# A change to a kernel

A Trainium2 kernel in raw Bass. Each change is traced through the code before it is run; then its result is given, and at the end why.

## The inputs

The reference program's inputs, by name, type and shape:

~~~text
L0_attn_x: float32 [4, 1024, 128]
L0_attn_ln1_w: float32 [128]
L0_attn_ln2_w: float32 [128]
L0_attn_w_in: float32 [256, 128]
L0_attn_w_gate: float32 [256, 128]
L0_attn_a_param: float32 [256]
L0_attn_w_a: float32 [256, 256]
L0_attn_w_out: float32 [128, 256]
L0_attn_w_mlp_gate: float32 [512, 128]
L0_attn_w_mlp_up: float32 [512, 128]
L0_attn_w_mlp_down: float32 [128, 512]
L0_ffn_gate_w: float32 [128, 8]
L0_ffn_Wg: float32 [8, 128, 352]
L0_ffn_Wu: float32 [8, 128, 352]
L0_ffn_Wd: float32 [8, 352, 128]
L0_ffn_Sg: float32 [128, 176]
L0_ffn_Su: float32 [128, 176]
L0_ffn_Sd: float32 [176, 128]
~~~

## The kernel

This version passes the check below. Parts that the changes do not touch are left out, as marked.

~~~python
from contextlib import ExitStack
import concourse.bass as bass
from concourse import mybir
F32 = mybir.dt.float32
F32R = mybir.dt.float32r
I32 = mybir.dt.int32
ALU = mybir.AluOpType
ACT = mybir.ActivationFunctionType
AX = mybir.AxisListType
P = 128
def gated_recurrent_moe_kernel(
    nc: bass.Bass,
# ... lines 13 to 31 left out
):
    BATCH, T, H = x.shape
    REC = w_in.shape[0]
    INTER = w_mlp_gate.shape[0]
    E, _, I = Wg.shape
    IS = Sg.shape[1]
    TOK = BATCH * T
    NT = TOK // P
    BT = 4
    BLK = BT * P
    NB = TOK // BLK
    RC = REC // P
    IC = INTER // P
# ... lines 45 to 52 left out
    ROOM = 2 * NT * E + TILES * E + NT * (P + 6)
# ... lines 54 to 56 left out
    slots = nc.dram_tensor("slots", (SLOTS, P), F32, kind="Internal").ap()
    moved = nc.dram_tensor("moved", (SLOTS, P), F32, kind="Internal").ap()
    with ExitStack() as ctx:
        def sb(name, shape, dt=F32):
            return ctx.enter_context(nc.sbuf_tensor(name, shape, dt))
        def sem(name):
            return ctx.enter_context(nc.semaphore(name))
        pair = [ctx.enter_context(nc.psum_tensor(f"pair{i}", [P, 2, 512], F32)) for i in range(3)]
        turned = ctx.enter_context(nc.psum_tensor("turned", [P, 512], F32))
        bytok = ctx.enter_context(nc.psum_tensor("bytok", [P, 512], F32))
        xn = sb("xn", [P, NT, P])
        ident = sb("ident", [P, P])
# ... lines 69 to 72 left out
        raw_router = sb("raw_router", [P, E])
        ln1 = sb("ln1", [P, 1])
        ln2 = sb("ln2", [P, 1])
        ap_sb = sb("ap_sb", [P, RC])
        ap_half = sb("ap_half", [P, RC])
        NREC = 3 * RC
        w_hi = sb("w_hi", [P, NREC + 2 * IC, P], F32R)
        w_lo = sb("w_lo", [P, NREC + 2 * IC, P], F32R)
        wout_t = sb("wout_t", [P, RC, P])
        wdown_t = sb("wdown_t", [P, IC, P])
# ... lines 83 to 89 stand in the diff
        mv = sb("mv", [P, NT, 2])
        std = sb("std", [P, NT])
        rstd = sb("rstd", [P, NT])
        msq = sb("msq", [P, NT])
        rms1 = sb("rms1", [P, NT])
        r1 = sb("r1", [P, NT])
        part_hi = sb("part_hi", [P, BLK], F32R)
        part_lo = sb("part_lo", [P, BLK], F32R)
# ... lines 98 to 108 left out
        tiles = sb("tiles", [P, E])
# ... lines 110 to 115 left out
        h_tok = sb("h_tok", [P, BT, P])
        hT_hi = sb("hT_hi", [P, BLK], F32R)
        hT_lo = sb("hT_lo", [P, BLK], F32R)
# ... lines 119 to 127 left out
        decay = sb("decay", [P, RC, BLK])
        state = sb("state", [P, RC, BLK])
# ... lines 130 to 137 left out
        ssq = sb("ssq", [P, BT])
        rms2 = sb("rms2", [P, BT])
        r2 = sb("r2", [P, BT])
        h2_tok = sb("h2_tok", [P, BT, P])
# ... lines 142 to 147 stand in the diff
        actT = rec_room[:, 0 : 2 * EC * P].rearrange("p (k d) -> p k d", k=2)
        silu_e = rec_room[:, 2 * RC * BLK : 2 * RC * BLK + 2 * I].rearrange("p (k d) -> p k d", k=2)
        y_tile = state[:, :, :].rearrange("p a b -> p (a b)")[:, 0 : 4 * P].rearrange("p (k d) -> p k d", d=P)
        act_e = sb("act_e", [P, 2, EC * P])
# ... lines 152 to 156 left out
        def carve(base, at, shape):
            size = 1
            for n in shape[1:]:
                size *= n
            flat = base[:, at[0] : at[0] + size]
            at[0] += size
            assert at[0] <= base.shape[1]
            if len(shape) == 2:
                return flat
            if len(shape) == 3:
                return flat.rearrange("p (a b) -> p a b", b=shape[2])
            assert len(shape) == 5
            return flat.rearrange("p (a b c d) -> p a b c d", b=shape[2], c=shape[3], d=shape[4])
        rec_raw = [0]
        raw_rec = carve(rec_room, rec_raw, [P, 2 * RC, P])
        raw_a = carve(rec_room, rec_raw, [P, RC, REC])
        raw_out = carve(rec_room, rec_raw, [P, REC])
        raw_down = carve(rec_room, rec_raw, [P, INTER])
        wa_t = carve(rec_room, rec_raw, [P, RC, REC])
        act_raw = [0]
        raw_mlp = carve(act_room, act_raw, [P, 2 * IC, P])
        raw_shared = carve(act_room, act_raw, [P, 2, SC * P])
        scaled = carve(act_room, act_raw, [P, NREC + 2 * IC, P])
        room = sb("room", [P, ROOM])
        early = [0]
        rank_of = carve(room, early, [P, NT, E])
        tile_no = carve(room, early, [P, TILES, E])
        restart = carve(room, early, [P, E, NT])
# ... lines 185 to 191 stand in the diff
        scratch = carve(room, routing, [P, NT, E])
        chosen = carve(room, routing, [P, E, NT])
        ranked = carve(room, routing, [P, 2, E * NT])
        ranks = ranked[:, 0, :].rearrange("p (e t) -> p e t", t=NT)
        count = ranked[:, 1, :].rearrange("p (e t) -> p e t", t=NT)
        steps = carve(room, routing, [P, E, NT])
        offset = carve(room, routing, [P, E, NT])
        slot = carve(room, routing, [P, E, NT])
        passed = carve(room, routing, [P, TILES, E])
# ... lines 201 to 206 stand in the diff
        up_loaded = sem("up_loaded")
        down_loaded = sem("down_loaded")
        zeroed = sem("zeroed")
# ... lines 210 to 216 left out
        rms1_done = sem("rms1_done")
        xn_done = sem("xn_done")
        ranks_taken = sem("ranks_taken")
        normal_done = sem("normal_done")
        x_tok_done = sem("x_tok_done")
        rstd_done = sem("rstd_done")
        wT_done = sem("wT_done")
        wT_taken = sem("wT_taken")
        waT_done = sem("waT_done")
        scaled_done = sem("scaled_done")
# ... lines 227 to 233 stand in the diff
        feed_done = sem("feed_done")
        scan_done = sem("scan_done")
        carry_done = sem("carry_done")
        r2_done = sem("r2_done")
        half_done = sem("half_done")
        product_done = sem("product_done")
        last_product_done = sem("last_product_done")
# ... lines 241 to 246 stand in the diff
        logits_taken = sem("logits_taken")
        route_step = sem("route_step")
        gap_done = sem("gap_done")
# ... lines 250 to 255 left out
        h_done = sem("h_done")
        hT_done = sem("hT_done")
        hT_hi_done = sem("hT_hi_done")
# ... lines 259 to 295 left out
        gathered = [sem(f"gathered{f}") for f in range(NB)]
# ... lines 297 to 301 left out
        GROUPS = [(0, 2 * RC), (2 * RC, NREC), (NREC, NREC + IC), (NREC + IC, NREC + 2 * IC)]
        PAIRS = 3 + SC + IC
        assert PAIRS % 3 == 0
# ... lines 305 to 328 stand in the diff
            sp.dma_start(sd_sb[:, 0, :], Sd[0:P, :]).then_inc(shared_loaded, 16)
            sp.dma_start(sd_sb[0 : IS - P, 1, :], Sd[P:IS, :]).then_inc(shared_loaded, 16)
            sp.dma_start(raw_up[:, :, 0:I], Wg.rearrange("e h i -> h e i")).then_inc(up_loaded, 16)
            sp.dma_start(raw_up[:, :, I:], Wu.rearrange("e h i -> h e i")).then_inc(up_loaded, 16)
# ... lines 333 to 337 left out
            sp.wait_ge(zeros_ready, 1)
            flat = slots.rearrange("(p n) d -> p (n d)", p=P)
            for c in range(0, SLOTS, ZW):
                n = min(ZW, SLOTS - c)
                sp.dma_start(flat[:, c : c + n], zeros[:, 0:n]).then_inc(zeroed, 16)
            sp.wait_ge(experts_known, 1)
            sp.dma_start(x_back[:, :, :], xt).then_inc(x_again, 16)
            def load_tile(i, j):
                sp.dma_start(x_tile[:, j % 4, :], slots[bass.ds((i * 4 + j) * P, P), :]).then_inc(
                    tile_loaded[j % 4], 16
                )
            def store_tile(i, j):
                sp.wait_ge(e_out_done, i * 4 + (j + 4))
                sp.dma_start(moved[bass.ds((i * 4 + j) * P, P), :], y_tile[:, j % 4, :]).then_inc(
                    tile_stored[j % 4], 16
                )
            sp.wait_ge(scattered, 16 * 2 * NT)
            sp.wait_ge(sh_out_done, HALF)
            for j in range(4):
                load_tile(0, j)
            for j in range(4):
                sp.wait_ge(eT_done, j + 1)
                load_tile(1, j)
            with sp.Fori(2, TILES // 4) as i:
                for j in range(4):
                    sp.wait_ge(eT_done, i * 4 + (j - 3))
                    load_tile(i, j)
                    store_tile(i - 2, j)
            for t in range(TILES - TILES % 4, TILES):
                sp.wait_ge(eT_done, t - 3)
# ... lines 368 to 370 left out
            def store(f):
                sp.wait_ge(gated_done, f + 1)
                sp.dma_start(ot[:, bass.ds(f * BT, BT), :], got[0][:, bass.ds(f * BT, BT), :]).then_inc(out_stored, 16)
            with sp.Fori(0, NB) as f:
                store(f)
            sp.wait_ge(out_stored, 16 * NB)
        @block.gpsimd
        def _(pool):
            pool.memset(zeros[:, :], 0.0).then_inc(zeros_ready, 1)
            pool.memset(ident[:, :], 0.0).then_inc(const_step, 1)
# ... lines 381 to 403 left out
            pool.memset(keep[:, 1 : NB : 2], 1.0).then_inc(consts_ready, 1)
            def weight_lo(n):
                c0, c1 = GROUPS[n]
                pool.wait_ge(w_hi_done, n + 1)
                pool.tensor_tensor(w_lo[:, c0:c1, :], scaled[:, c0:c1, :], w_hi[:, c0:c1, :].bitcast(F32),
# ... lines 409 to 425 stand in the diff
                    up_weight_lo(i * 2 + (j - 2))
            pool.wait_ge(shared_split, 1)
            pool.tensor_tensor(sh_lo[:, :, :], raw_shared[:, :, :], sh_hi[:, :, :].bitcast(F32),
                               ALU.subtract).then_inc(shared_split, 1)
            weight_lo(2)
            weight_lo(3)
# ... lines 432 to 435 left out
            pool.wait_ge(xn_done, NB)
# ... lines 437 to 449 left out
            def finish(f):
# ... lines 451 to 453 left out
                pool.tensor_tensor(got[0][:, rows, :], got[1][:, rows, :], s_tok[:, rows, :], ALU.mult).then_inc(
# ... lines 455 to 457 left out
                pool.tensor_tensor(got[0][:, rows, :], got[0][:, rows, :], x_back[:, rows, :], ALU.add).then_inc(
# ... lines 459 to 466 left out
            for f in range(NB - 3, NB - 1):
                finish(f)
        @block.tensor
        def _(pe):
            def split_product(dst, c_hi, c_lo, m_hi, m_lo):
# ... lines 472 to 532 stand in the diff
                    last = pe.transpose(turned[:, k * P : (k + 1) * P], h_tok[:, k, :], ident[:, :])
                last.then_inc(hT_done, 1)
            def rec_pair(n, b=None):
                first_chunk = (2 * RC, 0, RC)[n]
                if b is not None:
                    pe.wait_ge(mlp_act_done, b * IC + (n + 2 - IC))
# ... lines 539 to 542 left out
            def project(b):
# ... lines 544 to 546 left out
                for c in range(RC):
                    for k in range(BT):
                        last = pe.matmul(bytok[:, k * P : (k + 1) * P], y[:, c, k * P : (k + 1) * P], wout_t[:, c, :],
                                         start=(c == 0 and k == 0), stop=(c == RC - 1), skip_group_check=True)
                last.then_inc(proj_done, 1)
            def turn_block_x(b):
                pe.wait_ge(x_tok_done, b + 1)
                for k in range(BT):
# ... lines 555 to 561 stand in the diff
                        last = split_product(pair[c][:, g, :], sh_hi[:, g, c * P : (c + 1) * P],
                                             sh_lo[:, g, c * P : (c + 1) * P], part_hi[:, :], part_lo[:, :])
                    last.then_inc(pair_done, 1)
            def turn_h2(b):
                pe.wait_ge(h2_done, b + 1)
                for k in range(BT):
# ... lines 568 to 578 left out
            def mlp_up(b, ahead):
                pe.wait_ge(h2_lo_done, b + 1)
                for j in range(IC):
# ... lines 582 to 585 left out
                    if j == IC - 1:
                        pe.wait_ge(mlp_act_done, b * IC + 1)
# ... lines 588 to 592 left out
            def mlp_down(b, alone=False):
                if alone:
                    pe.wait_ge(shared_done, b + 1)
                else:
                    pe.wait_ge(mid_done, b + 2)
                    pe.wait_ge(mlp_act_done, b * IC + IC)
                for j in range(IC):
                    if alone:
                        pe.wait_ge(mlp_act_done, b * IC + j + 1)
# ... lines 602 to 606 left out
            def run_block(b, ahead=2, before=1):
# ... lines 608 to 616 left out
                if not before:
                    pe.wait_ge(shared_split, 2)
                    pe.wait_ge(w_lo_done, 4)
                shared_up(b, ahead)
                if before:
                    mlp_down(b - 1)
# ... lines 623 to 641 stand in the diff
                run_block(b)
            def e_turn(i, j):
                pe.wait_ge(tile_loaded[j % 4], i * 16 + (j // 4 + 1) * 16)
                pe.transpose(turned[:, 0:P], x_tile[:, j % 4, :], ident[:, :]).then_inc(eT_done, 1)
# ... lines 646 to 649 left out
            def e_up(i, j, turn_next=True):
# ... lines 651 to 655 left out
                for g in range(2):
                    dst = pair[j % 2][:, g, 0:I]
                    hi = hi_flat[:, bass.ds(e * (2 * I) + g * I, I)]
                    lo = lo_flat[:, bass.ds(e * (2 * I) + g * I, I)]
# ... lines 660 to 705 left out
            mlp_down(NB - 1, alone=True)
        @block.scalar
        def _(act):
            def root_of_variance(n):
                act.wait_ge(stats_done, n + 1)
                half = slice(n * NT // 2, (n + 1) * NT // 2)
# ... lines 712 to 724 stand in the diff
            def up_weight_hi(e):
                act.activation(up_hi[:, bass.ds(e, 1), :], raw_up[:, bass.ds(e, 1), :], ACT.Copy).then_inc(
                    up_hi_done, 1
                )
# ... lines 729 to 735 stand in the diff
            act.wait_ge(wT_done, 1)
            act.wait_ge(small_loaded, 16 * (3 + RC))
# ... lines 738 to 762 stand in the diff
                    last = act.activation(t_decay[:, c, :], pair[0][:, c, :], ACT.Tanh, bias=ap_half[:, c : c + 1],
                                          scale=0.5)
                last.then_inc(t_decay_done, 1)
            def rec_square(b):
                act.wait_ge(decay_done, b + 1)
                act.activation(square[:, :, :], decay[:, :, :], ACT.Square).then_inc(square_done, 1)
            def rec_x_in(q):
                act.wait_ge(pair_done, q + 2)
                act.activation(x_in[:, :, :], pair[1][:, :, :], ACT.Copy).then_inc(x_in_done, 1)
            def rec_gate(q):
                act.wait_ge(pair_done, q + 3)
                act.activation(t_gate[:, :, :], pair[2][:, :, :], ACT.Tanh, scale=0.5).then_inc(t_gate_done, 1)
            def rec_root(b):
                act.wait_ge(rest_done, b + 1)
                act.activation(root[:, :, :], rest[:, :, :], ACT.Sqrt, bias=tiny[:, 2:3]).then_inc(root_done, 1)
            def mid_squares(b):
                act.wait_ge(mid_done, b + 1)
                for k in range(BT):
                    act.activation(squares[:, k, :], s_tok[:, b * BT + k, :], ACT.Square,
                                   accum_out=ssq[:, k : k + 1]).then_inc(ssq_done, 1)
            def mid_root(b):
# ... lines 784 to 790 stand in the diff
                if n >= 2 + SC:
                    act.wait_ge(mlp_act_done, b * IC + (n - 2 - SC + 1))
                elif n >= 2:
                    act.wait_ge(sh_act_done, b * SC + (n - 2 + 1))
                act.activation(silu_b[:, n % 2, :], pair[n % 3][:, 0, :], ACT.Silu).then_inc(silu_done, 1)
            def run_block(b, ahead=2):
# ... lines 797 to 811 left out
                act.activation(h2_hi[:, :], turned[:, :], ACT.Copy).then_inc(h2_hi_done, 1)
# ... lines 813 to 815 left out
                act.activation(shared[:, bass.ds(b * BT, BT), :].rearrange("p t d -> p (t d)"), bytok[:, :],
                               ACT.Copy).then_inc(shared_done, 1)
                for n in range(SC, SC + IC):
                    take_silu(b, n, q + 3 * min(ahead, 1) + n)
                    if n == SC + 1 and ahead > 1:
                        h_hi(b + 2)
            def silu_final(f):
# ... lines 823 to 842 stand in the diff
            with act.Fori(1, HALF) as b:
                run_block(b)
            def e_hi(i, j):
                act.wait_ge(eT_done, i * 4 + (j + 1))
                act.activation(xe_hi[:, j % 2, :], turned[:, 0:P], ACT.Copy).then_inc(e_hi_done, 1)
            def e_silu(i, j):
# ... lines 849 to 851 left out
                act.activation(silu_e[:, j % 2, :], pair[j % 2][:, 0, 0:I], ACT.Silu).then_inc(e_silu_done, 1)
            def e_copy(i, j):
                act.wait_ge(e_actT_done, i * 4 + (j + 1))
                act.activation(actT[:, j % 2, :], pair[2][:, 0, 0 : EC * P], ACT.Copy).then_inc(e_copy_done, 1)
# ... lines 856 to 889 left out
        def _(dve):
            def flat(ap):
                return ap.rearrange("p a b -> p (a b)")
# ... lines 893 to 897 left out
            for n in range(4):
                dve.wait_ge(x_loaded[n], 16)
                for t in range(n * QT, (n + 1) * QT):
                    dve.bn_stats(st6[:, t, :], x_sb[:, t, :]).then_inc(stats_step, 1)
# ... lines 902 to 907 left out
            dve.reciprocal(rstd[:, :], std[:, :]).then_inc(rstd_done, 1)
            dve.wait_ge(rstd_done, 1)
            dve.tensor_tensor(msq[:, :], mv[:, :, 1], rstd[:, :], ALU.mult).then_inc(rstd_done, 1)
            dve.wait_ge(rstd_done, 2)
# ... lines 912 to 945 stand in the diff
                    last = dve.tensor_scalar(h_tok[:, k, :], xn[:, t, :], r1[:, bass.ds(t, 1)], None, ALU.mult)
                last.then_inc(h_done, 1)
            def h_lo(b):
                dve.wait_ge(hT_hi_done, b + 1)
                dve.tensor_tensor(hT_lo[:, :], turned[:, :], hT_hi[:, :].bitcast(F32), ALU.subtract).then_inc(
                    hT_lo_done, 1
                )
            def make_decay(b):
                dve.wait_ge(t_decay_done, b + 1)
                dve.tensor_scalar(decay[:, :, :], t_decay[:, :, :], 0.5, 0.5, ALU.mult, ALU.add).then_inc(decay_done, 1)
            def make_rest(b):
                dve.wait_ge(square_done, b + 1)
                dve.tensor_scalar(rest[:, :, :], square[:, :, :], -1.0, 1.0, ALU.mult, ALU.add).then_inc(rest_done, 1)
            def make_feed(b):
                dve.wait_ge(x_in_done, b + 1)
                dve.wait_ge(root_done, b + 1)
                dve.tensor_tensor(feed[:, :, :], root[:, :, :], x_in[:, :, :], ALU.mult).then_inc(feed_done, 1)
            def scan(b):
                dve.wait_ge(feed_done, b + 1)
                dve.wait_ge(carry_done, b + 1)
                for c in range(RC):
                    dve.tensor_tensor_scan(state[:, c, :], decay[:, c, :], feed[:, c, :], carry[:, c : c + 1],
                                           ALU.mult, ALU.add).then_inc(scan_done, 1)
            def make_y(b):
                dve.wait_ge(t_gate_done, b + 1)
                dve.wait_ge(scan_done, b * RC + RC)
                dve.tensor_scalar(carry[:, :], state[:, :, BLK - 1], keep[:, bass.ds(b + 1, 1)], None,
                                  ALU.mult).then_inc(carry_done, 1)
                dve.scalar_tensor_tensor(out=flat(y[:, :, :]), in0=flat(t_gate[:, :, :]), scalar=1.0,
                                         in1=flat(state[:, :, :]), op0=ALU.add, op1=ALU.mult).then_inc(y_done, 1)
            def tokens(ap, b):
                return ap[:, bass.ds(b * BT, BT), :].rearrange("p t d -> p (t d)")
            def middle(b):
                dve.wait_ge(proj_done, b + 1)
                dve.tensor_tensor(tokens(s_tok, b), bytok[:, :], tokens(xn, b), ALU.add).then_inc(mid_done, 1)
            def make_h2(b):
                dve.wait_ge(rms2_done, b + 1)
                dve.reciprocal(r2[:, :], rms2[:, :]).then_inc(r2_done, 1)
# ... lines 984 to 987 left out
            def make_h2_lo(b):
                dve.wait_ge(h2_hi_done, b + 1)
                dve.tensor_tensor(h2_lo[:, :], turned[:, :], h2_hi[:, :].bitcast(F32), ALU.subtract).then_inc(
                    h2_lo_done, 1
                )
            def shared_act(b, c):
                dve.wait_ge(silu_done, b * (SC + IC) + (c + 1))
                dve.tensor_tensor(sh_act[:, c, :], silu_b[:, c % 2, :], pair[c][:, 1, :], ALU.mult).then_inc(
                    sh_act_done, 1
                )
            def mlp_product(b, j):
                n = SC + j
                dve.wait_ge(silu_done, b * (SC + IC) + (n + 1))
                dve.tensor_tensor(mlp_act[:, j, :], silu_b[:, n % 2, :], pair[n % 3][:, 1, :], ALU.mult).then_inc(
                    mlp_act_done, 1
                )
            def make_s(b):
                dve.wait_ge(mlp_out_done, b + 1)
                dve.tensor_tensor(tokens(s_tok, b), bytok[:, :], tokens(s_tok, b), ALU.add).then_inc(s_done, 1)
            step = [0]
            def done(ins):
                step[0] += 1
                ins.then_inc(route_step, 1)
                dve.wait_ge(route_step, step[0])
            def best_of(values, top, one_hot):
                done(dve.tensor_reduce(top, values, AX.X, ALU.max))
                done(dve.tensor_tensor(scratch[:, :, :], values, each(top), ALU.is_equal))
# ... lines 1015 to 1027 stand in the diff
                dve.tensor_tensor(gap[:, :], m2[:, :], m1[:, :], ALU.subtract).then_inc(gap_done, 1)
            def shares():
                dve.wait_ge(egap_done, 1)
                done(dve.tensor_scalar(esum[:, :], egap[:, :], 1.0, None, ALU.add))
                done(dve.reciprocal(p1[:, :], esum[:, :]))
                done(dve.tensor_tensor(p2[:, :], egap[:, :], p1[:, :], ALU.mult))
            def place():
# ... lines 1035 to 1045 left out
                for c, one_hot in enumerate((first, second)):
                    done(dve.tensor_tensor(scratch[:, :, :], one_hot[:, :, :],
                                           slot[:, :, :].rearrange("p e t -> p t e"), ALU.mult))
                    done(dve.tensor_reduce(slot_f[:, c, :], scratch[:, :, :], AX.X, ALU.add))
                dve.tensor_copy(slot_i[:, :, :], slot_f[:, :, :]).then_inc(slots_known, 1)
                done(dve.tensor_tensor(passed[:, :, :], tile_no[:, :, :],
                                       tiles_to[:, :].unsqueeze(1).to_broadcast([P, TILES, E]), ALU.is_ge))
                done(dve.tensor_reduce(expert_f[:, :], passed[:, :, :], AX.X, ALU.add))
# ... lines 1054 to 1059 stand in the diff
                    at = bass.ds(f * BT + t, 1)
                    dve.scalar_tensor_tensor(out=got[0][:, at, :], in0=got[0][:, at, :], scalar=p1[:, at],
                                             in1=shared[:, at, :], op0=ALU.mult, op1=ALU.add).then_inc(half_done, 1)
                for t in range(BT):
                    at = bass.ds(f * BT + t, 1)
                    dve.wait_ge(half_done, f * BT + (t + 1))
# ... lines 1066 to 1068 left out
            def run_block(b, ahead=2, before=1, between=None, sums=()):
                dve.tensor_copy(h_tok[:, :, :], xn[:, bass.ds(b * BT, BT), :]).then_inc(x_tok_done, 1)
                middle(b)
                if between:
# ... lines 1073 to 1079 stand in the diff
                    add_experts(f)
                make_h2(b)
                if ahead:
                    make_feed(b + 1)
# ... lines 1084 to 1100 left out
                for j in range(2, IC):
                    mlp_product(b, j)
            dve.memset(carry[:, :], 0.0).then_inc(carry_done, 1)
            dve.engine_nop().then_inc(s_done, 1)
# ... lines 1105 to 1125 stand in the diff
            run_block(0, before=0, between=place)
            with dve.Fori(1, HALF) as b:
                run_block(b)
            def e_lo(i, j):
                dve.wait_ge(e_hi_done, i * 4 + (j + 1))
                dve.tensor_tensor(xe_lo[:, j % 2, :], turned[:, 0:P], xe_hi[:, j % 2, :].bitcast(F32),
                                  ALU.subtract).then_inc(e_lo_done, 1)
            def e_act(i, j):
# ... lines 1134 to 1136 left out
                dve.tensor_tensor(act_e[:, j % 2, 0:I], silu_e[:, j % 2, :], pair[j % 2][:, 1, 0:I],
                                  ALU.mult).then_inc(e_act_done, 1)
            def e_out(i, j):
# ... lines 1140 to 1142 left out
                dve.tensor_copy(y_tile[:, j % 4, :], pair[2][:, 1, 0:P]).then_inc(e_out_done, 1)
# ... lines 1144 to 1166 left out
            def finish_last(f):
# ... lines 1168 to 1170 left out
                dve.tensor_tensor(got[0][:, rows, :], got[1][:, rows, :], s_tok[:, rows, :], ALU.mult).then_inc(
# ... lines 1172 to 1176 left out
                dve.tensor_tensor(got[0][:, rows, :], got[0][:, rows, :], x_back[:, rows, :], ALU.add).then_inc(
# ... lines 1178 to 1212 left out
~~~

## The check

Each version is built for the chip and then run in the instruction-level simulator with its race detector on. The run must end, and the outputs must be finite and agree with the reference within bounds. A version can fail by a data race, a semaphore race, a deadlock, NaN or inf, wrong values, a read of memory that it has not written, or a refusal by the build. The simulator fills memory that was never written with NaN and refuses most reads of bytes that still belong to an earlier tile.

## Change 1, to the kernel above

~~~diff
--- before.py
+++ after.py
@@ -83,7 +83,6 @@
         sh_hi = sb("sh_hi", [P, 2, SC * P], F32R)
         sh_lo = sb("sh_lo", [P, 2, SC * P], F32R)
         sd_sb = sb("sd_sb", [P, SC, P])
-        rt_w = sb("rt_w", [P, 2 * E], F32R)
         up_hi = sb("up_hi", [P, E, 2 * I], F32R)
         up_lo = sb("up_lo", [P, E, 2 * I], F32R)
         wd_sb = sb("wd_sb", [P, E, EC * P])
@@ -142,6 +141,8 @@
         squares = h2_tok
         h2_hi = sb("h2_hi", [P, BLK], F32R)
         h2_lo = sb("h2_lo", [P, BLK], F32R)
+        xn_now = (h2_tok, state[:, 0, :].rearrange("p (t d) -> p t d", d=P))
+        xT = (decay[:, 0, :], decay[:, 1, :])
         x_tile = sh_act[:, :, :].rearrange("p a b -> p (a b)")[:, 0 : 4 * P].rearrange("p (k d) -> p k d", d=P)
         xe_hi = part_hi[:, 0 : 2 * P].rearrange("p (k d) -> p k d", d=P)
         xe_lo = part_lo[:, 0 : 2 * P].rearrange("p (k d) -> p k d", d=P)
@@ -185,7 +186,6 @@
         st6 = carve(room, early, [P, NT, 6])
         routing = [early[0]]
         x_sb = carve(room, early, [P, NT, P])
-        lg = carve(room, routing, [P, NT, 2 * E])
         logit = carve(room, routing, [P, NT, E])
         first = carve(room, routing, [P, NT, E])
         second = carve(room, routing, [P, NT, E])
@@ -201,6 +201,7 @@
         x_back = room[:, 0 : NT * P].rearrange("p (t d) -> p t d", d=P)
         x_loaded = [sem(f"x_loaded{n}") for n in range(4)]
         rec_loaded = sem("rec_loaded")
+        out_loaded = sem("out_loaded")
         small_loaded = sem("small_loaded")
         mlp_loaded = sem("mlp_loaded")
         shared_loaded = sem("shared_loaded")
@@ -227,7 +228,6 @@
         w_hi_done = sem("w_hi_done")
         w_lo_done = sem("w_lo_done")
         shared_split = sem("shared_split")
-        router_split = sem("router_split")
         waT_taken = sem("waT_taken")
         tiny_ready = sem("tiny_ready")
         stats_step = sem("stats_step")
@@ -241,6 +241,8 @@
         up_hi_done = sem("up_hi_done")
         up_lo_done = sem("up_lo_done")
         xT_done = sem("xT_done")
+        router_xT_done = sem("router_xT_done")
+        router_xT_taken = sem("router_xT_taken")
         xT_hi_done = sem("xT_hi_done")
         xT_lo_done = sem("xT_lo_done")
         logits_done = sem("logits_done")
@@ -305,24 +307,28 @@
         block = ctx.enter_context(nc.Block())
         @block.sync
         def _(sp):
-            for n in range(4):
+            def load_quarter(n):
                 sp.dma_start(x_sb[:, n * QT : (n + 1) * QT, :], xt[:, n * QT : (n + 1) * QT, :]).then_inc(
                     x_loaded[n], 16
                 )
+            load_quarter(0)
+            load_quarter(1)
+            sp.dma_start(raw_a[:, :, :], w_a.rearrange("(c p) h -> p c h", p=P)).then_inc(rec_loaded, 16)
             sp.dma_start(raw_rec[:, 0:RC, :], w_in.rearrange("(c p) h -> p c h", p=P)).then_inc(rec_loaded, 16)
             sp.dma_start(raw_rec[:, RC:, :], w_gate.rearrange("(c p) h -> p c h", p=P)).then_inc(rec_loaded, 16)
-            sp.dma_start(raw_a[:, :, :], w_a.rearrange("(c p) h -> p c h", p=P)).then_inc(rec_loaded, 16)
-            sp.dma_start(raw_out[:, :], w_out).then_inc(rec_loaded, 16)
-            sp.dma_start(raw_down[:, :], w_mlp_down).then_inc(rec_loaded, 16)
-            sp.dma_start(raw_mlp[:, 0:IC, :], w_mlp_gate.rearrange("(c p) h -> p c h", p=P)).then_inc(mlp_loaded, 16)
-            sp.dma_start(raw_mlp[:, IC:, :], w_mlp_up.rearrange("(c p) h -> p c h", p=P)).then_inc(mlp_loaded, 16)
-            sp.dma_start(raw_router[:, :], gate_w).then_inc(small_loaded, 16)
             sp.dma_start(ln1[:, :], ln1_w.rearrange("(p o) -> p o", o=1)).then_inc(small_loaded, 16)
             sp.dma_start(ln2[:, :], ln2_w.rearrange("(p o) -> p o", o=1)).then_inc(small_loaded, 16)
             for c in range(RC):
                 sp.dma_start(ap_sb[:, c : c + 1], a_param[c * P : (c + 1) * P].rearrange("(p o) -> p o", o=1)).then_inc(
                     small_loaded, 16
                 )
+            sp.dma_start(raw_router[:, :], gate_w).then_inc(small_loaded, 16)
+            load_quarter(2)
+            load_quarter(3)
+            sp.dma_start(raw_out[:, :], w_out).then_inc(out_loaded, 16)
+            sp.dma_start(raw_down[:, :], w_mlp_down).then_inc(out_loaded, 16)
+            sp.dma_start(raw_mlp[:, 0:IC, :], w_mlp_gate.rearrange("(c p) h -> p c h", p=P)).then_inc(mlp_loaded, 16)
+            sp.dma_start(raw_mlp[:, IC:, :], w_mlp_up.rearrange("(c p) h -> p c h", p=P)).then_inc(mlp_loaded, 16)
             sp.wait_ge(pads_ready, 3)
             sp.dma_start(raw_shared[:, 0, 0:IS], Sg).then_inc(shared_loaded, 16)
             sp.dma_start(raw_shared[:, 1, 0:IS], Su).then_inc(shared_loaded, 16)
@@ -409,17 +415,17 @@
                                    ALU.subtract).then_inc(w_lo_done, 1)
             def keep_xn(i, j):
                 pool.wait_ge(normal_done, i * 2 + (j + 1))
-                pool.tensor_copy(xn[:, bass.ds((i * 2 + j) * BT, BT), :], (h_tok, h2_tok)[j % 2][:, :, :]).then_inc(
+                pool.tensor_copy(xn[:, bass.ds((i * 2 + j) * BT, BT), :], xn_now[j % 2][:, :, :]).then_inc(
                     xn_done, 1
                 )
             def up_weight_lo(e):
                 pool.wait_ge(up_hi_done, e + 1)
                 pool.tensor_tensor(up_lo[:, bass.ds(e, 1), :], raw_up[:, bass.ds(e, 1), :],
                                    up_hi[:, bass.ds(e, 1), :].bitcast(F32), ALU.subtract).then_inc(up_lo_done, 1)
+            keep_xn(0, 0)
             weight_lo(0)
-            keep_xn(0, 0)
+            weight_lo(1)
             keep_xn(0, 1)
-            weight_lo(1)
             with pool.Fori(0, NB // 2 - 1) as i:
                 for j in range(2, 4):
                     keep_xn(i, j)
@@ -472,61 +478,45 @@
                 pe.matmul(dst, c_hi, m_hi, start=True, stop=False)
                 pe.matmul(dst, c_lo, m_hi, start=False, stop=False)
                 return pe.matmul(dst, c_hi, m_lo, start=False, stop=True)
+            banks = [pair[0][:, 0, :], pair[0][:, 1, :], pair[1][:, 0, :], pair[1][:, 1, :]]
+            def turn_weights(bank, tiles):
+                for c, tile in enumerate(tiles):
+                    last = pe.transpose(bank[:, c * P : (c + 1) * P], tile, ident[:, :])
+                return last
+            def columns(ap, count):
+                return [ap[:, c * P : (c + 1) * P] for c in range(count)]
             pe.wait_ge(consts_ready, 1)
-            pe.wait_ge(rec_loaded, 16 * 5)
-            banks = [pair[0][:, 0, :], pair[0][:, 1, :], pair[1][:, 0, :], pair[1][:, 1, :]]
-            for c in range(RC):
-                for j in range(RC):
-                    last = pe.transpose(pair[2][:, 0, (j * RC + c) * P : (j * RC + c + 1) * P],
-                                        raw_a[:, c, j * P : (j + 1) * P], ident[:, :])
-            last.then_inc(waT_done, 1)
-            for c in range(2 * RC):
-                last = pe.transpose(banks[0][:, c * P : (c + 1) * P], raw_rec[:, c, :], ident[:, :])
-            last.then_inc(wT_done, 1)
-            for c in range(RC):
-                last = pe.transpose(banks[1][:, c * P : (c + 1) * P], raw_out[:, c * P : (c + 1) * P], ident[:, :])
-            last.then_inc(wT_done, 1)
-            for c in range(IC):
-                last = pe.transpose(banks[2][:, c * P : (c + 1) * P], raw_down[:, c * P : (c + 1) * P], ident[:, :])
-            last.then_inc(wT_done, 1)
-            pe.wait_ge(mlp_loaded, 32)
+            pe.wait_ge(rec_loaded, 16 * 3)
+            turn_weights(turned, [raw_a[:, c, j * P : (j + 1) * P] for j in range(RC) for c in range(RC)]).then_inc(
+                waT_done, 1
+            )
+            turn_weights(banks[0], [raw_rec[:, c, :] for c in range(2 * RC)]).then_inc(wT_done, 1)
             pe.wait_ge(waT_taken, 1)
-            for c in range(IC):
-                last = pe.transpose(pair[2][:, 0, c * P : (c + 1) * P], raw_mlp[:, c, :], ident[:, :])
-            last.then_inc(wT_done, 1)
             for j in range(RC):
                 last = pe.matmul(banks[3][:, 0:REC], raw_rec[:, j, :], wa_t[:, j, :], start=(j == 0), stop=(j == RC - 1))
             last.then_inc(wT_done, 1)
+            pe.wait_ge(out_loaded, 32)
+            turn_weights(banks[1], columns(raw_out, RC)).then_inc(wT_done, 1)
+            turn_weights(banks[2], columns(raw_down, IC)).then_inc(wT_done, 1)
+            pe.wait_ge(mlp_loaded, 32)
+            turn_weights(turned, [raw_mlp[:, c, :] for c in range(IC)]).then_inc(wT_done, 1)
             pe.wait_ge(wT_taken, 1)
-            for c in range(IC):
-                last = pe.transpose(banks[0][:, c * P : (c + 1) * P], raw_mlp[:, IC + c, :], ident[:, :])
-            last.then_inc(wT_done, 1)
+            turn_weights(banks[0], [raw_mlp[:, IC + c, :] for c in range(IC)]).then_inc(wT_done, 1)
+            router_banks = (bytok, pair[2][:, 0, :])
+            logits_ps = pair[2][:, 1, 0 : NT * E].rearrange("p (t e) -> p t e", e=E)
             def turn_x(i, j):
                 pe.wait_ge(normal_done, i * 2 + (j + 1))
                 if not (isinstance(i, int) and i * 2 + j < 2):
-                    pe.wait_ge(xT_lo_done, i * 2 + (j - 1))
+                    pe.wait_ge(router_xT_taken, i * 2 + (j - 1))
                 for k in range(BT):
-                    last = pe.transpose((turned, bytok)[j % 2][:, k * P : (k + 1) * P],
-                                        (h_tok, h2_tok)[j % 2][:, k, :], ident[:, :])
-                last.then_inc(xT_done, 1)
-            logits_ps = pair[2][:, 1, :].rearrange("p (t e) -> p t e", e=2 * E)
+                    last = pe.transpose(router_banks[j % 2][:, k * P : (k + 1) * P], xn_now[j % 2][:, k, :], ident[:, :])
+                last.then_inc(router_xT_done, 1)
             def logits(i, j):
-                pe.wait_ge(xT_lo_done, i * 2 + (j + 1))
-                hi, lo = ((part_hi, part_lo), (hT_hi, hT_lo))[j % 2]
+                pe.wait_ge(router_xT_taken, i * 2 + (j + 1))
                 for k in range(BT):
-                    dst = logits_ps[:, (i * 2 + j) * BT + k, :]
-                    pe.matmul(dst, hi[:, k * P : (k + 1) * P], rt_w[:, :], start=True, stop=False)
-                    last = pe.matmul(dst, lo[:, k * P : (k + 1) * P], rt_w[:, :], start=False, stop=True)
+                    last = pe.matmul(logits_ps[:, (i * 2 + j) * BT + k, :], xT[j % 2][:, k * P : (k + 1) * P],
+                                     raw_router[:, :], start=True, stop=True)
                 last.then_inc(logits_done, 1)
-            pe.wait_ge(router_split, 2)
-            turn_x(0, 0)
-            turn_x(0, 1)
-            with pe.Fori(0, NB // 2 - 1) as i:
-                for j in range(2):
-                    logits(i, j)
-                    turn_x(i, j + 2)
-            logits(0, NB - 2)
-            logits(0, NB - 1)
             def turn_h(b):
                 pe.wait_ge(h_done, b + 1)
                 for k in range(BT):
@@ -555,7 +545,7 @@
                     last = pe.transpose(turned[:, k * P : (k + 1) * P], h_tok[:, k, :], ident[:, :])
                 last.then_inc(xT_done, 1)
             def shared_up(b, ahead):
-                pe.wait_ge(xT_lo_done, b + (NB + 1))
+                pe.wait_ge(xT_lo_done, b + 1)
                 for c in range(SC):
                     pe.wait_ge((t_decay_done, x_in_done)[c], b + 1 + min(ahead, 1))
                     for g in range(2):
@@ -623,19 +613,27 @@
                 turn_h2(b)
                 shared_down(b)
                 mlp_up(b, ahead)
-            pe.wait_ge(w_lo_done, 2)
+            turn_x(0, 0)
             pe.wait_ge(scaled_done, 2)
             turn_h(0)
+            turn_x(0, 1)
+            pe.wait_ge(w_lo_done, 2)
             pe.wait_ge(hT_lo_done, 1)
             rec_pair(0)
             rec_pair(1)
+            with pe.Fori(0, NB // 2 - 1) as i:
+                for j in range(2):
+                    logits(i, j)
+                    turn_x(i, j + 2)
+            logits(0, NB - 2)
+            logits(0, NB - 1)
             pe.wait_ge(logits_taken, 1)
             rec_pair(2)
+            turn_h(1)
             every = chosen[:, :, :].rearrange("p e t -> p (e t)")
             pe.wait_ge(chosen_done, 1)
             pe.matmul(bytok[:, 0 : E * NT], below[:, :], every, start=True, stop=True)
             pe.matmul(bytok[:, E * NT : 2 * E * NT], ones[:, :], every, start=True, stop=True).then_inc(ranks_done, 1)
-            turn_h(1)
             pe.wait_ge(ranks_taken, 1)
             run_block(0, before=0)
             with pe.Fori(1, HALF) as b:
@@ -712,13 +710,14 @@
                 act.activation(std[:, half], mv[:, half, 1], ACT.Sqrt, bias=tiny[:, 0:1]).then_inc(std_done, 1)
             def take(dst, src, scale=1.0):
                 return act.activation(dst.rearrange("p a b -> p (a b)"), src, ACT.Copy, scale=scale)
-            def x_hi(i, j):
-                act.wait_ge(xT_done, i * 2 + (j + 1))
+            def take_x(i, j):
+                act.wait_ge(router_xT_done, i * 2 + (j + 1))
                 if not (isinstance(i, int) and i * 2 + j < 2):
                     act.wait_ge(logits_done, i * 2 + (j - 1))
-                act.activation((part_hi, hT_hi)[j % 2][:, :], (turned, bytok)[j % 2][:, :], ACT.Copy).then_inc(
-                    xT_hi_done, 1
-                )
+                act.activation(xT[j % 2], (bytok[:, :], pair[2][:, 0, :])[j % 2], ACT.Copy).then_inc(router_xT_taken, 1)
+            def h_hi(b):
+                act.wait_ge(hT_done, b + 1)
+                act.activation(hT_hi[:, :], turned[:, :], ACT.Copy).then_inc(hT_hi_done, 1)
             def weight_hi(n):
                 c0, c1 = GROUPS[n]
                 act.activation(w_hi[:, c0:c1, :], scaled[:, c0:c1, :], ACT.Copy).then_inc(w_hi_done, 1)
@@ -729,7 +728,7 @@
             act.wait_ge(tiny_ready, 3)
             root_of_variance(0)
             act.wait_ge(waT_done, 1)
-            take(wa_t[:, :, :], pair[2][:, 0, 0 : RC * REC]).then_inc(waT_taken, 1)
+            take(wa_t[:, :, :], turned[:, :]).then_inc(waT_taken, 1)
             root_of_variance(1)
             act.wait_ge(msq_done, 1)
             act.activation(rms1[:, :], msq[:, :], ACT.Sqrt, bias=tiny[:, 1:2]).then_inc(rms1_done, 1)
@@ -738,25 +737,24 @@
             take(scaled[:, 0 : 2 * RC, :], pair[0][:, 0, :], ln1[:, 0:1]).then_inc(wT_taken, 1)
             act.wait_ge(wT_taken, 1)
             weight_hi(0)
-            x_hi(0, 0)
+            act.wait_ge(wT_done, 2)
+            take(scaled[:, 2 * RC : NREC, :], pair[1][:, 1, 0:REC], ln1[:, 0:1]).then_inc(wT_taken, 1)
+            act.wait_ge(wT_taken, 2)
+            weight_hi(1)
+            take_x(0, 0)
             act.wait_ge(wT_done, 5)
-            take(scaled[:, 2 * RC : NREC, :], pair[1][:, 1, 0:REC], ln1[:, 0:1]).then_inc(wT_taken, 1)
+            take(scaled[:, NREC : NREC + IC, :], turned[:, :], ln2[:, 0:1]).then_inc(scaled_done, 1)
             take(wout_t[:, :, :], pair[0][:, 1, 0:REC], 0.5).then_inc(wT_taken, 1)
-            x_hi(0, 1)
             take(wdown_t[:, :, :], pair[1][:, 0, :]).then_inc(wT_taken, 1)
-            take(scaled[:, NREC : NREC + IC, :], pair[2][:, 0, :], ln2[:, 0:1]).then_inc(scaled_done, 1)
-            act.wait_ge(wT_taken, 4)
-            weight_hi(1)
             act.wait_ge(wT_done, 6)
             take(scaled[:, NREC + IC :, :], pair[0][:, 0, :], ln2[:, 0:1]).then_inc(scaled_done, 1)
+            h_hi(0)
+            take_x(0, 1)
             act.wait_ge(up_loaded, 32)
             with act.Fori(0, NB // 2 - 1) as i:
                 for j in range(2, 4):
-                    x_hi(i, j)
+                    take_x(i, j)
                     up_weight_hi(i * 2 + (j - 2))
-            def h_hi(b):
-                act.wait_ge(hT_done, b + 1)
-                act.activation(hT_hi[:, :], turned[:, :], ACT.Copy).then_inc(hT_hi_done, 1)
             def rec_decay(b, q):
                 act.wait_ge(pair_done, q + 1)
                 for c in range(RC):
@@ -784,7 +782,7 @@
                 act.wait_ge(ssq_done, b * BT + BT)
                 act.activation(rms2[:, :], ssq[:, :], ACT.Sqrt, bias=tiny[:, 1:2], scale=1.0 / H).then_inc(rms2_done, 1)
             def block_x_hi(b):
-                act.wait_ge(xT_done, b + (NB + 1))
+                act.wait_ge(xT_done, b + 1)
                 act.activation(part_hi[:, :], turned[:, :], ACT.Copy).then_inc(xT_hi_done, 1)
             def take_silu(b, n, q):
                 act.wait_ge(pair_done, q + 1)
@@ -823,20 +821,19 @@
                 act.wait_ge(summed, f + 1)
                 rows = got[1][:, bass.ds(f * BT, BT), :]
                 act.activation(rows, rows, ACT.Silu).then_inc(silu_f_done, 1)
-            h_hi(0)
+            rec_decay(0, 0)
+            rec_x_in(0)
             act.wait_ge(shared_loaded, 64)
             act.activation(sh_hi[:, :, :], raw_shared[:, :, :], ACT.Copy).then_inc(shared_split, 1)
+            rec_square(0)
+            rec_gate(0)
+            rec_root(0)
+            h_hi(1)
             act.wait_ge(scaled_done, 2)
             weight_hi(2)
-            rec_decay(0, 0)
-            rec_x_in(0)
             weight_hi(3)
-            rec_gate(0)
-            rec_square(0)
             act.wait_ge(gap_done, 1)
             act.activation(egap[:, :], gap[:, :], ACT.Exp).then_inc(egap_done, 1)
-            rec_root(0)
-            h_hi(1)
             for e in range(NB - 2, E):
                 up_weight_hi(e)
             run_block(0)
@@ -912,34 +909,21 @@
             dve.tensor_tensor(msq[:, :], msq[:, :], rstd[:, :], ALU.mult).then_inc(msq_done, 1)
             dve.wait_ge(small_loaded, 16 * (3 + RC))
             dve.tensor_scalar(ap_half[:, :], ap_sb[:, :], 0.5, None, ALU.mult)
-            dve.tensor_copy(rt_w[:, 0:E], raw_router[:, :]).then_inc(router_split, 1)
-            dve.wait_ge(router_split, 1)
-            dve.tensor_tensor(rt_w[:, E:], raw_router[:, :], rt_w[:, 0:E].bitcast(F32), ALU.subtract).then_inc(
-                router_split, 1
-            )
+            dve.wait_ge(rms1_done, 1)
+            dve.reciprocal(r1[:, :], rms1[:, :]).then_inc(rstd_done, 1)
             def normalise(i, j):
                 if not (isinstance(i, int) and i * 2 + j < 2):
                     dve.wait_ge(xn_done, i * 2 + (j - 1))
                 for k in range(BT):
                     t = (i * 2 + j) * BT + k
-                    last = dve.tensor_scalar((h_tok, h2_tok)[j % 2][:, k, :], x_sb[:, t, :], mv[:, t, 0:1],
+                    last = dve.tensor_scalar(xn_now[j % 2][:, k, :], x_sb[:, t, :], mv[:, t, 0:1],
                                              rstd[:, bass.ds(t, 1)], ALU.subtract, ALU.mult)
                 last.then_inc(normal_done, 1)
-            def x_lo(n, j=0):
-                dve.wait_ge(xT_hi_done, n + 1)
-                hi, lo = ((part_hi, part_lo), (hT_hi, hT_lo))[j % 2]
-                dve.tensor_tensor(lo[:, :], (turned, bytok)[j % 2][:, :], hi[:, :].bitcast(F32),
-                                  ALU.subtract).then_inc(xT_lo_done, 1)
-            normalise(0, 0)
-            normalise(0, 1)
-            with dve.Fori(0, NB // 2 - 1) as i:
-                for j in range(2):
-                    x_lo(i * 2 + j, j)
-                    normalise(i, j + 2)
-            x_lo(NB - 2, 0)
-            x_lo(NB - 1, 1)
-            dve.wait_ge(rms1_done, 1)
-            dve.reciprocal(r1[:, :], rms1[:, :]).then_inc(rstd_done, 1)
+            def x_lo(b):
+                dve.wait_ge(xT_hi_done, b + 1)
+                dve.tensor_tensor(part_lo[:, :], turned[:, :], part_hi[:, :].bitcast(F32), ALU.subtract).then_inc(
+                    xT_lo_done, 1
+                )
             def make_h(b):
                 for k in range(BT):
                     t = b * BT + k
@@ -1015,13 +999,13 @@
                 done(dve.tensor_tensor(scratch[:, :, :], scratch[:, :, :], rank_of[:, :, :], ALU.mult))
                 done(dve.tensor_reduce(best[:, :], scratch[:, :, :], AX.X, ALU.max))
                 done(dve.tensor_tensor(one_hot, scratch[:, :, :], each(best[:, :]), ALU.is_equal))
-            def choose():
-                dve.tensor_copy(flat(lg[:, :, :]), pair[2][:, 1, :]).then_inc(logits_taken, 1)
+            def choose_first():
+                dve.tensor_copy(flat(logit[:, :, :]), pair[2][:, 1, 0 : NT * E]).then_inc(logits_taken, 1)
                 dve.wait_ge(logits_taken, 1)
-                done(dve.tensor_tensor(logit[:, :, :], lg[:, :, 0:E], lg[:, :, E:], ALU.add))
                 best_of(logit[:, :, :], m1[:, :], first[:, :, :])
                 done(dve.scalar_tensor_tensor(out=logit[:, :, :], in0=first[:, :, :], scalar=-BIG, in1=logit[:, :, :],
                                               op0=ALU.mult, op1=ALU.add))
+            def choose_second():
                 best_of(logit[:, :, :], m2[:, :], second[:, :, :])
                 dve.tensor_tensor(chosen[:, :, :].rearrange("p e t -> p t e"), first[:, :, :], second[:, :, :],
                                   ALU.add).then_inc(chosen_done, 1)
@@ -1054,6 +1038,7 @@
                 dve.tensor_scalar(expert_i[:, :], expert_f[:, :], float(E - 1), None, ALU.min).then_inc(
                     experts_known, 1
                 )
+                shares()
             def add_experts(f):
                 dve.wait_ge(gathered[f], 16 * 2 * BT)
                 for t in range(BT):
@@ -1073,7 +1058,7 @@
                     between()
                 if ahead:
                     make_decay(b + 1)
-                x_lo(b + NB)
+                x_lo(b)
                 if ahead:
                     make_rest(b + 1)
                 for f in sums[:1]:
@@ -1105,21 +1090,29 @@
             dve.engine_nop().then_inc(e_out_done, 3)
             dve.engine_nop().then_inc(e_act_done, 1)
             dve.engine_nop().then_inc(e_copy_done, 2)
+            normalise(0, 0)
             dve.wait_ge(rstd_done, 3)
+            dve.wait_ge(normal_done, 1)
+            for k in range(BT):
+                last = dve.tensor_scalar(h_tok[:, k, :], xn_now[0][:, k, :], r1[:, k : k + 1], None, ALU.mult)
+            last.then_inc(h_done, 1)
+            normalise(0, 1)
+            h_lo(0)
+            with dve.Fori(0, NB // 2 - 1) as i:
+                for j in range(2, 4):
+                    normalise(i, j)
+            dve.wait_ge(logits_done, NB)
+            make_decay(0)
             dve.wait_ge(xn_done, NB)
-            make_h(0)
-            h_lo(0)
+            make_h(1)
             dve.wait_ge(consts_ready, 6)
-            dve.wait_ge(logits_done, NB)
-            choose()
-            make_decay(0)
+            choose_first()
+            make_rest(0)
+            choose_second()
+            make_feed(0)
+            scan(0)
             dve.wait_ge(ranks_done, 1)
             dve.tensor_copy(flat(ranked[:, :, :]), bytok[:, :]).then_inc(ranks_taken, 1)
-            make_rest(0)
-            make_h(1)
-            shares()
-            make_feed(0)
-            scan(0)
             make_y(0)
             h_lo(1)
             dve.wait_ge(ranks_taken, 1)
~~~

### Trace

1. The diff, hunk by hunk.
- `rt_w` and `lg` go. The SBUF need falls, and `logit` starts where `lg` did in `room`.
- `xn_now = (h2_tok, state[:, 0, :])` and `xT = (decay[:, 0, :], decay[:, 1, :])` are new aliases.
- Semaphores: `out_loaded`, `router_xT_done` and `router_xT_taken` come, `router_split` goes.
- sync: the loads are reordered, and `raw_out`/`raw_down` count on `out_loaded`.
- gpsimd: `keep_xn` reads `xn_now`, and `weight_lo(1)` precedes `keep_xn(0, 1)`.
- tensor: weight turns are reordered over `turned` and `banks`. `turn_x` writes `bytok` or `pair[2][:, 0]`. `logits` is one fp32 product into `pair[2][:, 1]`. The router loop follows `rec_pair(0)` and `rec_pair(1)`.
- scalar: `take_x` replaces `x_hi`, weight takes are reordered, and `h_hi(0)` comes earlier.
- vector: the router's `x_lo` is removed, the loop holds only `normalise`, and `choose` is split.
- `x_lo(b)`, `block_x_hi` and `shared_up` lose their `NB` offset.

2. Loads. PE waits `rec_loaded` 48; three DMAs give 48 in all (`raw_a` and two `raw_rec`). `out_loaded` 32 has two DMAs. `small_loaded` still has 3 + RC. All are full-total waits, so these close.

3. Weight turns. The list for `turned` runs j outer and c inner, the old place `j * RC + c`. ACT copies `turned` to `wa_t` and increments `waT_taken`, and PE waits for that before the product with `wa_t` and before `turned` takes the mlp weights. `wT_done` is 1 for banks[0], 2 for banks[3], 3 for banks[1], 4 for banks[2], 5 for `turned`, 6 for banks[0] again. ACT takes banks[0] at 1 and banks[3] at 2, then `turned`, banks[1] and banks[2] at 5. The rewrite of banks[0] waits `wT_taken` 1. `turn_h(0)` waits `scaled_done` 2, after the ACT copy out of `turned`. Each reader has its writer.

4. Does the start deadlock? ACT blocks in `take_x(0, 0)` on `router_xT_done` 1. PE reaches `turn_x(0, 0)` with only `wT_taken` 1, the loads and `normal_done` 1 needed. DVE gives `normal_done` 1 in `normalise(0, 0)`, after `rms1_done`, which ACT issued earlier. ACT then passes `wT_done` 5 and 6 and gives `scaled_done` 2. PE does `turn_h(0)` once DVE has made `h_done` 1. `h_hi(0)` follows, then `turn_x(0, 1)` with `normal_done` 2. Pool's `weight_lo(1)` needs `w_hi_done` 2, and ACT has issued that before `take_x(0, 0)`. No cycle.

5. PSUM for the router. `turn_x` n=2 rewrites `bytok` after `router_xT_taken` 1. `take_x` n=2 rewrites `decay[:, 0]` after `logits_done` 1. Logits go to `pair[2][:, 1]`, while ACT reads `pair[2][:, 0]`, another bank. The old copy of a whole 512-column bank into `lg` gives NT·2E = 512, so the new one fills NT·E = 256 columns. `rec_pair(2)` rewrites `pair[2]` after `logits_taken` 1. These close.

6. The `xT` alias. `make_decay(0)` writes `decay` after `dve.wait_ge(logits_done, NB)`. The last logits have read it by then, and `take_x` wrote it before them. Closed.

7. The `xn_now` alias. Who reads each slot? Two engines: Pool in `keep_xn(n)`, counted by `xn_done`, and PE in `turn_x(n)`, counted by `router_xT_done`. `normalise(n)` rewrites slot n%2, so it must follow both readers of block n-2. Its only wait is `dve.wait_ge(xn_done, i * 2 + (j - 1))`, which counts Pool. Formerly the DVE loop ran `x_lo(i * 2 + j, j)` before `normalise(i, j + 2)`; its `xT_hi_done` wait implied the transposes were complete. That line is removed. Does something else order PE?

8. First trip, n=2, slot `h2_tok`. DVE has passed `h_lo(0)`, which waits `hT_hi_done` 1. That comes from `h_hi(0)`, which waits `hT_done` 1 from `turn_h(0)`, issued on PE after `turn_x(0, 0)`. The Trainium skill's TensorE page says matmuls start and complete in program order, and a transpose is a matmul in transpose mode. The read of block 0 is ordered. This one closes.

9. n=3, slot `state[:, 0, :]`. `normalise(0, 3)` waits `xn_done` 2. `keep_xn(0, 1)` gives it after `normal_done` 2 and `weight_lo(1)`; neither involves `turn_x(0, 1)`. The `h_lo(0)` chain reaches `turn_h(0)`, which comes before `turn_x(0, 1)` on PE. So DVE's write and PE's transposes of block 1 have no edge between them.

10. n=4, slot `h2_tok`. The wait is `xn_done` 3, from `keep_xn(0, 2)`, which needs only `normal_done` 3 and earlier Pool work. PE reaches `turn_x(0, 2)` only after `w_lo_done` 2, `hT_lo_done` 1, `rec_pair(0)`, `rec_pair(1)`, `logits(0, 0)` and `turn_x`'s own waits. DVE goes from `h_lo(0)` through blocks 2 and 3 and then writes block 4, held only by Pool's copy. PE may well turn block 4's data as block 2.

11. Could Pool's `up_weight_lo` bring an order later? `keep_xn(m)` for m ≥ 3 follows `up_weight_lo(m-3)`, which waits `up_hi_done` m-2. ACT gives that after `take_x(m-1)`, hence after turns 0 to m-1. `normalise(n)` sees m = n-2, so turns up to n-3 are covered. Turn n-2, the one needed, is not. With E·NT = 256 and BT = 4 a plausible NB is 8; the middle trip n=5 covers turns up to 2 and needs 3, and the last, n=7, covers up to 4 and needs 5. The gap of one block recurs on every trip from n=3.

12. After the loop. `scan(0)` writes `state` following `logits_done` NB (all PE turns) and `xn_done` NB (all Pool copies). `make_h(1)` rewrites `h_tok` after `h_lo(0)`, so `turn_h(0)` is complete. `h_hi(1)` rewrites `hT_hi` after `rec_gate(0)` waited `pair_done` 3. `rec_gate(0)` needs `logits_taken`, which DVE gives after `make_decay(0)`, whose `t_decay_done` ACT gives earlier. `rec_root(0)` follows `make_rest(0)`, and `make_feed(0)` follows `choose_second`. No cycle shows. `xT_done`, `xT_hi_done` and `xT_lo_done` now count only block turns, so `b + 1` is consistent.

13. Weighing. Loads, weight banks, `decay` reuse and counts hold, and no deadlock is found. The unordered pair is DVE's `normalise(n)` write against PE's `turn_x(n-2)` read of `xn_now[n % 2]`, from n=3 on. It is missing on every schedule. Wrong router logits could follow, but the race comes first. The forecast is a data race on `state[:, 0, :]` or `h2_tok`.

Verdict before the run: it fails with a data race (chance of passing: 4 in 100).

### Result

The version failed with a data race.

~~~text
RaceCondition: Single-core race (core 0)
WRITE(state) without proper synchronization with prior op READ(state) which is PE instruction #33, but this WRITE is only synchronized with PE instructions through #32.
Prior Instruction I-842 :  PE Matmult wait:S[normal_done]>=2 out=[dt.float32@pair2_set:[[1024, 128], [1, 128]]] in=[dt.float32@ident_set:[[128, 128], [1, 128]], dt.float32@state_set:[[1024, 128], [1, 128]]] start_tensor_calc=True stop_tensor_calc=True is_transpose=True tile_size=(128, 128) tile_position=(0, 0) 
Current Instruction I-3033 : DVE TensorScalarPtr out=[dt.float32@state_set:[[1024, 128], [1, 128]]] in=[dt.float32@room_set:R[DVE_tmp_3044][[5368, 128], [1, 128]], dt.float32@mv_set:R[DVE_tmp_3050][[64, 128], [1, 1]], dt.float32@rstd_set:R[DVE_tmp_3054][[32, 128], [1, 1]]] op0=AluOpType.subtract reverse0=False op1=AluOpType.mult reverse1=False apply_transpose=False is_tensor_scalar_addr=False is_scalar_tensor_tensor=False is_tensor_tensor_scan=False negate_second_output=False 
~~~

## Trying a fix

Step 9 found this fault: PE #33, I-842, waiting `normal_done` 2, is `turn_x(0, 1)` reading `state`; DVE I-3033 is the loop's `normalise`, ordered only through #32. It needs a wait for the turn of block n-2, which also covers step 10's `h2_tok`.

~~~diff
--- before.py
+++ after.py
@@ -915,4 +915,5 @@
                 if not (isinstance(i, int) and i * 2 + j < 2):
                     dve.wait_ge(xn_done, i * 2 + (j - 1))
+                    dve.wait_ge(router_xT_done, i * 2 + (j - 1))
                 for k in range(BT):
                     t = (i * 2 + j) * BT + k
~~~

A `router_xT_done` count of n-1 means that turns 0 to n-2 have completed, so both readers of slot n%2 precede the rewrite. The turn of n-2 needs `normal_done` n-1, which DVE has already given, so no cycle appears; `h_lo(0)` precedes the loop and frees PE for `rec_pair(0)`. No space is added. A fault that this race hid, perhaps in the reordered weight turns or left-out lines, remains the main risk. Chance of passing: 86 in 100.

The patched version passed the check.

The run confirms that the added wait removes the reported race without exposing another fault in simulation; the patched version was not run on a chip. The patch cures the fault. It gives up DVE's freedom to rewrite a slot before PE has turned it; at block 2, `h_lo(0)` already ordered that turn. The forecast's "both readers" leaves out DVE's own read of `xn_now[0]` for `h_tok`, which `h_lo(0)` waits behind.

## Why change 1 failed

The deciding rule is that a rewrite must be ordered, by its own wait or through a chain of waits, after every other engine's read of the slot's old contents; it comes from the code and the message. Before the change, `x_lo`'s `xT_hi_done` wait, through ACT's `xT_done` wait, supplied PE's part. The Trainium skill's overview says engines run in parallel, ordered only by semaphores, and calls unsynced access a real hazard; a chip could compute wrong router logits (not run).

The trace in hindsight. The forecast of the trace was right, and step 9 decided it. Step 11 is false in "The gap of one block recurs on every trip from n=3": at n=4 no `up_weight_lo` precedes `keep_xn(0, 2)`, so cover ends at turn 0 while turn 2 is needed, a gap of two. Step 7's "Two engines" omits DVE, which reads `xn_now[0]` to make `h_tok`; `h_lo(0)` waits behind that result. Step 4's "only `wT_taken` 1, the loads and `normal_done` 1" omits `consts_ready` 1 and `waT_taken` 1. Step 11 guessed NB 8; the printed `rstd_set` row of 32 gives NT 32, hence 8. The patched version's pass supports, in simulation, the trace's findings that no deadlock arises and that the counts close.

To carry over. When a step that held a wait leaves the loop that rewrites a reused slot, list every engine that reads the slot and check that the rewrite is still ordered, by a wait of its own or through other waits, after each read of the old contents.
